# A change to a kernel

A Trainium2 kernel in raw Bass. Each change is traced through the code before it is run; then its result is given, and at the end why.

## The inputs

From the reference program:

~~~python
kernel_name = 'mk_perceiver_d1_seqx_r4_138c11'
~~~

The reference program's inputs, by name, type and shape:

~~~text
x: float32 [32, 64, 256]
ctx_1024: float32 [32, 1601, 256]
L0_xattn_Wq: float32 [256, 256]
L0_xattn_bq: float32 [256]
L0_xattn_Wk: float32 [256, 256]
L0_xattn_bk: float32 [256]
L0_xattn_Wv: float32 [256, 256]
L0_xattn_bv: float32 [256]
L0_xattn_Wp: float32 [256, 256]
L0_xattn_bp: float32 [256]
L0_attn_attn_circuit_params: float32 [16, 16]
L0_attn_ffn_circuit_params: float32 [16]
L0_attn_w1: float32 [1024, 16]
L0_attn_b1: float32 [1024]
L0_attn_w2: float32 [256, 1024]
L0_attn_b2: float32 [256]
L0_attn_gamma1: float32 [256]
L0_attn_beta1: float32 [256]
L0_attn_gamma2: float32 [256]
L0_attn_beta2: float32 [256]
L0_ffn_sg: float32 [704, 256]
L0_ffn_su: float32 [704, 256]
L0_ffn_sd: float32 [256, 704]
L0_ffn_rg: float32 [7, 704, 256]
L0_ffn_ru: float32 [7, 704, 256]
L0_ffn_rd: float32 [7, 256, 704]
L0_ffn_wr: float32 [7, 256]
L0_ffn_rb: float32 [7]
~~~

## The kernel

This version passes the check below. Parts that the changes do not touch are left out, as marked.

~~~python
import numpy as np
from contextlib import ExitStack
import concourse.bass as bass
from concourse import mybir
F32 = mybir.dt.float32
F32R = mybir.dt.float32r
ALU = mybir.AluOpType
ACT = mybir.ActivationFunctionType
AX = mybir.AxisListType
P = 128
B, SQ, D = 32, 64, 256
SK = 1601
H, HD = 16, 16
NC = D // P
PAIRS = H // 2
QK = 4
KQ = 402
SKP = QK * KQ
# ... lines 19 to 22 left out
NT = B * SQ // P
# ... lines 24 to 30 left out
HALF = PAIRS // NC
STACK = 3 * 32
PIECES = 2
COPIES = 16 * 3 * HALF
SCALE = float(HD) ** 0.5
EPS = 1e-5
FF = 1024
FC = FF // P
E, EI = 7, 704
EC = -(-EI // P)
NEXP = E + 1
TOK = B * SQ
GT = 4
NG = NT // GT
BR = 256
BJ = BR // P
TOPK = 2
NBLK = (TOPK * TOK + E * (BR - 1)) // BR
HEAD = TOK // BR // 2
NALL = NBLK + 2 * HEAD
SLOTS = NBLK * BJ
PLACES = (1 + TOPK * NT) * P
COMBINED_IN = {NALL - 3: range(0, 4), NALL - 2: range(4, 9), NALL - 1: range(9, NT)}
TWO_PI_PARTS = (6.28125, 2.0 * np.pi - 6.28125)
# ... lines 55 to 198 stand in the diff
        id_sb = sb("a_id", [P, P])
        bd = sb("a_bd", [STACK, 2, PAIRS, P], F32R)
        own = sb("a_own", [P, 2])
        tick = sb("a_tick", [P, 1])
        nmax = sb("a_nmax", [P, 2, PAIRS])
        esum, rinv = sb("a_esum", [P, 2, PAIRS]), sb("a_rinv", [P, HALF])
        scale = sb("a_sc", [P, HALF, 2, HD])
        scale_T, o_first = sb("a_sT", [P, 2 * SQ]), sb("a_os", [P, SQ])
        oT = sb("a_oT", [P, NC, P])
# ... lines 208 to 213 stand in the diff
        w_split, ctx_hi_done, ctx_split, bd_zeroed, ticked = sem("a_ws"), sem("a_ch"), sem("a_cs"), sem("a_bz"), sem("a_tk")
        kv_filled, k_hi_done, kv_copied = sem("a_kvf"), sem("a_khd"), sem("a_kvc")
        s_filled, max_ready, probs_ready = sem("a_sf"), sem("a_mr"), sem("a_pr")
        t_filled, t_copied_act, t_copied_dve = sem("a_tf"), sem("a_tca"), sem("a_tcd")
        own_set, sum_inverse, scale_ready, scale_turned, scale_copied = sem("a_ow"), sem("a_sui"), sem("a_sr"), sem("a_stu"), sem("a_sco")
        o_filled, o_scaled_done, o_normed = sem("a_of"), sem("a_od"), sem("a_on")
        y_filled, x1_biased, x1_ready, x1_summed, x1_free = sem("a_yf"), sem("a_xb"), sem("a_x1r"), sem("a_x1s"), sem("a_x1f")
# ... lines 221 to 227 stand in the diff
                for i, part in enumerate((0, 0, 1)):
                    for e in range(2):
                        r = 32 * i + HD * e
                        src = q_scr[part, :, bass.ds(n * SQ, SQ)].rearrange("(p e d) t -> e d p t", e=2, d=HD)[e]
                        sp.dma_start(bd[r:r + HD, slot, :, SQ * e:SQ * (e + 1)].bitcast(F32), src).then_inc(q_loaded, 16)
            def stack_keys(n, m, z):
                sp.wait_ge(kv_copied, STEPS * n + STEP_ORDER.index(("k", m, QK // PIECES * (z + 1) - 1)) + 1)
                cols = slice(z * SKP // PIECES, (z + 1) * SKP // PIECES)
                for j in range(HALF):
                    if z == 0 and j > 1 and not (isinstance(n, int) and n == 0):
                        sp.wait_ge(s_filled, PAIRS * (n - 1) + HALF * m + j + 1)
                    for i, part in enumerate((k_hi, k_lo, k_hi)):
                        sp.dma_start(k_st[32 * i:32 * i + 32, HALF * m + j, cols].bitcast(F32),
# ... lines 241 to 255 stand in the diff
                for b in range(2):
                    n = 2 * it + b
                    ahead = not (last and b == 1)
                    stack_keys(n, 1, 1)
                    if ahead:
                        if not (first and b == 0):
                            sp.wait_ge(s_filled, PAIRS * n)
                        fill_queries(n + 1, 1 - b)
# ... lines 264 to 267 left out
                    if b == 0 and not first:
                        sp.wait_ge(x1_free, 16 * it - 15)
                        sp.dma_start(x_t[:], x[bass.ds(it - 1, 1)].rearrange("a p d -> (a p) d")).then_inc(x_loaded, 16)
# ... lines 271 to 277 left out
                    if b == 0 and not first:
                        sp.wait_ge(x1_summed, 2 * it)
                        sp.dma_start(x1_scr[bass.ds(it - 1, 1)].rearrange("a p d -> (a p) d"), x_t[:]).then_inc(x1_free, 16)
# ... lines 281 to 285 left out
            sp.dma_start(x_t[:], x[NT - 1]).then_inc(x_loaded, 16)
            sp.wait_ge(x1_summed, 2 * NT)
            sp.dma_start(x1_scr[NT - 1], x_t[:]).then_inc(x1_free, 16)
            sp.wait_ge(x1_free, 16 * NT + 1)
        @block.gpsimd
        def _(pool):
            def split_ctx(n, s, k, src):
                nc.gpsimd.tensor_tensor(out=tick[:], in0=tick[:], in1=tick[:], op=ALU.mult).then_inc(ticked, 1)
                nc.gpsimd.tensor_copy(c_hi[:, s, k], src).then_inc(ctx_hi_done, 1)
                pool.wait_ge(ctx_hi_done, NC * (n - 1) + k + 1)
                for q in range(QK):
# ... lines 297 to 303 stand in the diff
            for k in range(NC):
                split_ctx(1, 1, k, first_ctx[:, 1, k])
            def body(it):
                for b in range(2):
                    n = 2 * it + b
                    pool.wait_ge(kv_filled, STEPS * (n + 1))
                    for k in range(NC):
                        pool.wait_ge(ctx_loaded, 16 * (NC * n + k + 1))
                        split_ctx(n + 2, b, k, raw[:])
            for it in range(NT - 1):
                body(it)
        @block.scalar
        def _(act):
            def copy_tiles(g, p, i):
                act.wait_ge(t_filled, TG * g + i + 1)
                nc.scalar.copy(pT[:, p % HALF, 4 * i:4 * i + 4, :], ps_t[:, i % 2, :].rearrange("p (t q) -> p t q", q=P)).then_inc(t_copied_act, 1)
            def exponentials(g, b, p):
                act.wait_ge(max_ready, g + 1)
# ... lines 322 to 332 stand in the diff
                    for p in range(PAIRS):
                        g = PAIRS * n + p
                        prev = not first or b > 0 or p > 0
                        if prev:
                            copy_tiles(g - 1, (p - 1) % PAIRS, 0)
                            copy_tiles(g - 1, (p - 1) % PAIRS, 1)
                            if p % HALF == 0:
                                copy_tiles(g - 1, (p - 1) % PAIRS, 2)
                        exponentials(g, b, p)
                        if prev and p % HALF > 0:
                            copy_tiles(g - 1, (p - 1) % PAIRS, 2)
            for it in range(NT):
                body(it, it == 0)
            g = PAIRS * B - 1
            for i in range(3):
                copy_tiles(g, PAIRS - 1, i)
        @block.vector
        def _(dve):
            def take_scores(g, b, p, behind):
                dve.wait_ge(s_filled, g + 1)
                if behind:
                    dve.wait_ge(t_filled, TG * (g - 1))
                nc.vector.tensor_scalar(probs[:, p % 2, :].rearrange("p (b k) -> p b k", b=QK), ps_s[:, :, 0:KQ], -1.0, None,
                                        ALU.mult, ALU.min, accum_out=nmax[:, b, p:p + 1]).then_inc(max_ready, 1)
# ... lines 357 to 378 left out
            def copy_tail(g, p):
                dve.wait_ge(t_filled, TG * (g + 1))
                nc.vector.tensor_copy(pT[0:KTL, p % HALF, KT - 1, :], ps_t[0:KTL, (TG - 1) % 2, 0:P]).then_inc(t_copied_dve, 1)
            def copy_scale(w):
                dve.wait_ge(scale_turned, w + 1)
                nc.vector.tensor_copy(scale_T[:], ps_t[:, (TG - 1) % 2, P:2 * P]).then_inc(scale_copied, 1)
            def spread_scale(w, pairs, b, h):
# ... lines 386 to 388 left out
                nc.vector.tensor_tensor(scale[:], rinv[:].unsqueeze(2).unsqueeze(3).to_broadcast([P, HALF, 2, HD]),
                                        own[:].unsqueeze(1).unsqueeze(3).to_broadcast([P, HALF, 2, HD]), ALU.mult).then_inc(scale_ready, 1)
            def normalise(w, b, h):
                dve.wait_ge(scale_copied, w + 1)
                dve.wait_ge(o_filled, w + 1)
                nc.vector.tensor_tensor(o_first[:], ps_o[:, 0:SQ], scale_T[:, 0:SQ], ALU.mult).then_inc(o_scaled_done, 1)
                nc.vector.tensor_tensor(ps_o[:, P:P + SQ], ps_o[:, SQ:P], scale_T[:, SQ:P], ALU.mult).then_inc(o_scaled_done, 1)
                dve.wait_ge(o_scaled_done, 2 * w + 2)
                nc.vector.scalar_tensor_tensor(out=oT[:, h, SQ * b:SQ * (b + 1)], in0=ps_o[:, P:P + SQ], scalar=bv_sb[:, h:h + 1],
                                               in1=o_first[:], op0=ALU.add, op1=ALU.add).then_inc(o_normed, 1)
            def residual(t):
                dve.wait_ge(x_loaded, 16 * (t + 1))
                nc.vector.tensor_tensor(x_t[:], x_t[:], bp_sb[:], ALU.add).then_inc(x1_biased, 1)
                dve.wait_ge(x1_biased, t + 1)
                dve.wait_ge(y_filled, t + 1)
                nc.vector.tensor_tensor(x_t[:], ps_t[:, 1, D:2 * D], x_t[:], ALU.add).then_inc(x1_ready, 1)
                dve.wait_ge(x1_ready, t + 1)
# ... lines 406 to 422 stand in the diff
            def body(it, first, last):
                for b in range(2):
                    n = 2 * it + b
                    ahead = not (last and b == 1)
                    for p in range(PAIRS):
# ... lines 428 to 434 left out
                        if p % HALF == 0:
                            if ahead:
                                copy_step(n + 1, 1 - b, SLOT_STEPS[p][0], ps_k)
                            if prev:
# ... lines 439 to 442 left out
                                normalise(w, of, h)
# ... lines 444 to 458 left out
        def _(pe):
# ... lines 460 to 463 left out
            def step(n, slot, s, bank):
                kind, *at = STEP_ORDER[s]
                if kind == "k":
                    m, q = at
                    for k in range(NC):
                        mm = three(bank[:, 0:KQ], [w[:, 0, k, m * P:(m + 1) * P] for w in (w_hi, w_lo)],
                                   [c[:, slot, k, q * KQ:(q + 1) * KQ] for c in (c_hi, c_lo)], k == 0, k == NC - 1)
                else:
                    for t in range(at[0], min(at[0] + 2, KT)):
                        r = rows_keys(t)
                        for k in range(NC):
                            mm = three(bank[0:r, (t % 2) * D:(t % 2 + 1) * D],
# ... lines 476 to 486 left out
            def scores(b, p):
                for q in range(QK):
                    mm = nc.tensor.matmul(ps_s[:, q, 0:KQ], bd[:, b, p, :], k_st[:, p, q * KQ:(q + 1) * KQ], start=True, stop=True)
                mm.then_inc(s_filled, 1)
            def turn(g, p, i, behind):
                if i >= 2:
                    pe.wait_ge(t_copied_act, 3 * g + i - 1)
                elif behind:
                    pe.wait_ge(t_copied_act if i == 0 else t_copied_dve, 3 * g if i == 0 else g)
                for t in range(4 * i, min(4 * i + 4, KT)):
                    r = rows_keys(t)
                    mm = nc.tensor.transpose(ps_t[0:r, i % 2, (t % 4) * P:(t % 4 + 1) * P],
                                             probs[:, p % 2, t * P:t * P + r], id_sb[:])
                mm.then_inc(t_filled, 1)
            def turn_scale(w):
                pe.wait_ge(scale_ready, w + 1)
                nc.tensor.transpose(ps_t[:, (TG - 1) % 2, P:2 * P], scale[:].rearrange("p j e d -> p (j e d)"), id_sb[:]).then_inc(scale_turned, 1)
            def weigh(g, b, h):
                pe.wait_ge(t_copied_act, 3 * g - 1)
                for t in range(KT):
# ... lines 507 to 511 left out
                    for j in range(HALF):
                        p = HALF * h + j
                        mm = nc.tensor.matmul(ps_o[32 * j:32 * j + 32, 0:P], v_sb[0:r, b, t, 32 * p:32 * p + 32], pT[0:r, j, t, :],
                                              start=(t == 0), stop=(t == KT - 1))
                mm.then_inc(o_filled, 1)
            def project_out(t):
                pe.wait_ge(o_normed, 4 * t + 4)
# ... lines 519 to 528 stand in the diff
            pe.wait_ge(kv_copied, STEPS)
            def body(it, first, last):
                for b in range(2):
# ... lines 532 to 534 left out
                    for p in range(PAIRS):
# ... lines 536 to 538 left out
                        if p % HALF == 0:
# ... lines 540 to 544 left out
                            if prev:
                                pe.wait_ge(probs_ready, g)
                                turn(g - 1, (p - 1) % PAIRS, 0, many)
                                turn(g - 1, (p - 1) % PAIRS, 1, many)
# ... lines 549 to 552 left out
                            if prev:
                                turn(g - 1, (p - 1) % PAIRS, 2, many)
# ... lines 555 to 594 left out
        self.eng, self.sem, self.n = eng, sem, 0
# ... lines 596 to 599 left out
    def wait(self, n=None):
        self.eng.wait_ge(self.sem, self.n if n is None else n)
def circuit_ffn(nc, x1_scr, x1_mv, rows, w1, b1, w2, wr, rb, ident, x2_scr, rows_scr, lg):
    with ExitStack() as ctx:
        sb = lambda n, s, d=F32: ctx.enter_context(nc.sbuf_tensor(n, s, d))
        ps = lambda n, s: ctx.enter_context(nc.psum_tensor(n, s, F32))
        sem = lambda n: ctx.enter_context(nc.semaphore(n))
# ... lines 607 to 609 left out
        stats, mv, vare, expo, rstd = sb("f_st", [P, NT, 6]), sb("f_mv", [P, NT, 2]), sb("f_va", [P, NT]), sb("f_ex", [P, NT]), sb("f_rs", [P, NT])
        scale, shift = sb("f_scl", [P, NT]), sb("f_sft", [P, NT])
# ... lines 612 to 616 left out
        wr_sb, rb_sb, id_sb = sb("f_wr", [P, NC, E]), sb("f_rb", [P, E]), sb("f_id", [P, P])
        qT, hT = sb("f_qT", [3 * HD, TOK], F32R), sb("f_hT", [P, 2, FC, 512])
        xT = sb("f_xT", [P, NT // 2, 2 * NC, P])
        ps_q, ps_h, ps_f, ps_x, ps_l = ps("f_psq", [3 * HD, 512]), ps("f_psh", [P, 2, 512]), ps("f_psf", [P, 2, 512]), ps("f_psx", [P, 2, 512]), ps("f_psl", [P, 512])
        zero = sb("f_zero", [P, D])
        zeroed, loaded, expo_set, consts_set, stored, dv = sem("f_ze"), sem("f_ld"), sem("f_es"), sem("f_cs"), sem("f_st"), sem("f_dv")
        GROUPS = ((0, 2), (2, 2), (4, 4), (8, 4), (12, 2), (14, 2))
# ... lines 624 to 627 left out
        var_done, rstd_done, scale_set, centred = ([sem(f"f_{n}{i}") for i in range(4)] for n in ("vd", "rd", "ss", "ce"))
# ... lines 629 to 633 left out
        block = ctx.enter_context(nc.Block())
# ... lines 635 to 658 left out
        tiles = lambda g: slice(GROUPS[g][0], sum(GROUPS[g]))
# ... lines 660 to 664 left out
        def _(sp):
            for g in range(len(GROUPS)):
                sp.dma_start(x1[:, tiles(g), :], x1_scr[tiles(g)].rearrange("t p d -> p t d")).then_inc(x1_loaded[g], 16)
                if g == 0:
                    for dst, src in ((row, rows), (w1_raw, w1), (id_sb, ident), (b1_sb, b1), (w2_sb, w2), (wr_sb, wr), (rb_sb, rb)):
                        sp.dma_start(dst[:], src).then_inc(loaded, 16)
            sp.wait_ge(zeroed, 1)
            sp.dma_start(rows_scr[0:P, :], zero[:]).then_inc(stored, 16)
            for g in range(len(GROUPS)):
                sp.wait_ge(x2_ready, g + 1)
                sp.dma_start(x2_scr[tiles(g)].rearrange("t p d -> p t d"), x1[:, tiles(g), :]).then_inc(stored, 16)
                sp.wait_ge(centred[3], g + 1)
                t0, n = GROUPS[g]
                for k in range(TOPK):
                    r0 = (1 + k * NT + t0) * P
                    sp.dma_start(rows_scr[r0:r0 + n * P, :].rearrange("(t p) d -> p t d", p=P), a[:, tiles(g), :]).then_inc(stored, 16)
            sp.wait_ge(stored, 16 * (1 + (1 + TOPK) * len(GROUPS)))
        @block.gpsimd
        def _(pool):
            nc.gpsimd.memset(expo[:], -0.5).then_inc(expo_set, 1)
            pool.wait_ge(expo_set, 1)
            pool.wait_ge(var_done[0], 1)
            nc.gpsimd.tensor_tensor(out=rstd[:], in0=vare[:], in1=expo[:], op=ALU.pow).then_inc(rstd_done[0], 1)
            nc.gpsimd.memset(heads[:], 0.0).then_inc(heads_zeroed, 1)
            nc.gpsimd.memset(q_heads[:], 0.0).then_inc(heads_zeroed, 1)
            nc.gpsimd.memset(zero[:], 0.0).then_inc(zeroed, 1)
            for stage, g in POOL_ORDER:
                n = int(stage[-1])
                pool.wait_ge(var_done[n], g + 1)
                nc.gpsimd.tensor_tensor(out=rstd[:, tiles(g)], in0=vare[:, tiles(g)], in1=expo[:, tiles(g)], op=ALU.pow).then_inc(rstd_done[n], 1)
# ... lines 695 to 701 left out
            def sums(g, n, src):
                for i in each(g):
                    ch(nc.vector.bn_stats(out=stats[:, i, :], in_=src[:, i, :]))
                ch.wait()
                for i in each(g):
                    ch(nc.vector.bn_aggr(out=mv[:, i, :], in_=stats[:, i, :]))
                ch.wait()
                nc.vector.tensor_scalar(vare[:, tiles(g)], mv[:, tiles(g), 1], EPS, None, ALU.add).then_inc(var_done[n], 1)
# ... lines 710 to 782 left out
        def _(act):
# ... lines 784 to 789 left out
            for stage, g in ACT_ORDER:
# ... lines 791 to 804 left out
                elif stage == "q_cos":
                    act.wait_ge(q_angle, g + 1)
                    nc.scalar.activation(q_heads[:, tiles(g), 0], qn[:, tiles(g), 0], ACT.Sin, bias=half_pi[:, 0:1], scale=-2.0 * np.pi)
                    nc.scalar.activation(qc[:, tiles(g), 1:HD], qn[:, tiles(g), 1:HD], ACT.Sin, bias=half_pi[:, 0:1],
                                         scale=-2.0 * np.pi).then_inc(q_cosines, 1)
# ... lines 810 to 828 left out
        def _(pe):
            pe.wait_ge(loaded, 16 * 7)
            pe.wait_ge(w1_split, 1)
            for stage, g in PE_ORDER:
                if stage == "turn_q":
# ... lines 834 to 837 left out
                    for j in range(n):
                        mm = nc.tensor.transpose(ps_q[:, j * P:(j + 1) * P], qt[:, t0 + j].rearrange("p s d -> p (s d)").bitcast(F32), id_sb[:])
                    mm.then_inc(qt_filled, 1)
                elif stage == "expand":
# ... lines 842 to 847 left out
                    nc.tensor.matmul(ps_h[:, i % 2, 0:n * P], w1_sb[:, j * P:(j + 1) * P], qT[:, t0 * P:(t0 + n) * P], start=True, stop=True).then_inc(h_filled, 1)
                elif stage == "contract":
# ... lines 850 to 854 left out
                    for j in range(2):
                        n = 2 * g + j - GROUPS[at][0]
                        for m in range(FC):
                            mm = nc.tensor.matmul(ps_f[:, g % 2, j * D:(j + 1) * D], hT[:, at % 2, m, n * P:(n + 1) * P], w2_sb[:, m, :],
                                                  start=(m == 0), stop=(m == FC - 1))
                    mm.then_inc(f_filled, 1)
                elif stage == "turn_x":
# ... lines 862 to 865 left out
                    for j in range(2):
                        for k in range(NC):
                            mm = nc.tensor.transpose(ps_x[:, g % 2, (NC * j + k) * P:(NC * j + k + 1) * P], a[:, 2 * g + j, k * P:(k + 1) * P], id_sb[:])
                    mm.then_inc(xt_filled, 1)
                elif stage == "logits":
                    pe.wait_ge(xt_copied, g + 1)
                    for j in range(2):
                        i = 2 * g + j
                        for k in range(NC):
                            mm = nc.tensor.matmul(ps_l[:, i * E:(i + 1) * E], xT[:, g, NC * j + k, :], wr_sb[:, k, :], start=(k == 0), stop=(k == NC - 1))
                    mm.then_inc(l_filled, 1)
def experts(nc, x2_scr, rows_scr, lg, ys_scr, wgu, wd, ident, tri, counts, out):
    with ExitStack() as ctx:
        sb = lambda n, s, d=F32: ctx.enter_context(nc.sbuf_tensor(n, s, d))
        ps = lambda n, s: ctx.enter_context(nc.psum_tensor(n, s, F32))
        sem = lambda n: ctx.enter_context(nc.semaphore(n))
        I32 = mybir.dt.int32
        acc, id_sb = sb("e_acc", [P, NT, D]), sb("e_id", [P, P])
        big = sb("e_big", [P, NT * TOPK * D], F32R)
        fetched = big[:].bitcast(F32).rearrange("p (t k d) -> p t k d", k=TOPK, d=D)
# ... lines 886 to 888 left out
        gu_raw, d_raw = sb("e_gur", [P, 2, NC, 2 * EI]), sb("e_dr", [P, 2, EC, D])
        gu_hi, gu_lo = (sb(f"e_gu{n}", [P, 2, NC, 2 * EI], F32R) for n in ("h", "l"))
        d_hi, d_lo = (sb(f"e_d{n}", [P, 2, EC, D], F32R) for n in ("h", "l"))
        silu = sb("e_sg", [P, 2, BR])
        h_hi, h_lo = (sb(f"e_h{n}", [P, 2, EC, BR], F32R) for n in ("h", "l"))
        xb = sb("e_xb", [P, 2, BJ, D])
        x_hi, x_lo = (sb(f"e_x{n}", [P, 2, NC, BR], F32R) for n in ("h", "l"))
        yb = sb("e_yb", [P, 2, BJ, D])
# ... lines 897 to 910 left out
        plan_loaded, acc_loaded = sem("e_ld"), sem("e_al")
        gu_loaded, d_loaded, rows_loaded, rows_gathered = ([sem(f"e_{n}{s}") for s in range(2)] for n in ("gl", "dl", "rl", "rg"))
        dv, exp_in, exp_done, taken_ready, ranks_filled, ranks_read, ids_ready, ticked = (
            sem("e_dv"), sem("e_ei"), sem("e_ed"), sem("e_tr"), sem("e_rf"), sem("e_rr"), sem("e_ir"), sem("e_tk"))
        high_hot, high_values, low_hot_ready, value_ready, table_filled, table_split, table_ready = (
            sem("e_hh1"), sem("e_hv"), sem("e_lh"), sem("e_vr"), sem("e_tf"), sem("e_ts"), sem("e_tbr"))
        gu_hi_done, gu_split, d_hi_done, d_split = sem("e_gh"), sem("e_gs"), sem("e_dh"), sem("e_ds")
        x_filled, x_hi_done, x_split = sem("e_xf"), sem("e_xh"), sem("e_xs")
        gu_filled, silu_done, h_done, h_hi_done, h_split = sem("e_gf"), sem("e_sd"), sem("e_hd"), sem("e_hh"), sem("e_hs")
        y_filled, y_copied, y_added = sem("e_yf"), sem("e_yc"), sem("e_ya")
        y_stored = [sem(f"e_ys{s}") for s in range(2)]
        fetched_loaded, half_combined, combined, stored = [sem(f"e_ga{q}") for q in range(NG)], sem("e_hc"), sem("e_co"), sem("e_st")
        block = ctx.enter_context(nc.Block())
        REST = EI - (EC - 1) * P
        HALVES = (slice(0, 3 * 2 * P), slice(3 * 2 * P, 2 * EI))
        LAST = HEAD + NBLK - 1
        SETS = NBLK + 2
        def shared(b):
# ... lines 929 to 937 left out
        @block.sync
        def _(sp):
            def load_rows(b, s):
                r0 = P + BR * (b if b < HEAD else b - NBLK)
                for j in range(BJ):
                    sp.dma_start(xb[:, s, j, :], rows_scr[r0 + j * P:r0 + (j + 1) * P, :]).then_inc(rows_loaded[s], 16)
            def load_gu(e, s):
                sp.dma_start(gu_raw[:, s], wgu[bass.ds(e, 1)].rearrange("a p k i -> p (a k) i")).then_inc(gu_loaded[s], 16)
            def load_d(e, s):
                sp.dma_start(d_raw[:, s], wd[bass.ds(e, 1)].rearrange("a p k i -> p (a k) i")).then_inc(d_loaded[s], 16)
# ... lines 948 to 988 left out
        def _(pool):
# ... lines 990 to 1246 left out
        def _(pe):
# ... lines 1248 to 1251 left out
            def turn_rows(b, s):
                if shared(b):
                    pe.wait_ge(rows_loaded[s], 16 * BJ * ((b if b < HEAD else b - NBLK) // 2 + 1))
                else:
                    pe.wait_ge(rows_gathered[s], 16 * BJ * ((b - HEAD) // 2 + 1))
                if b == TABLE_BLOCK + 1:
                    pe.wait_ge(table_ready, 1)
                if not (b < 2):
                    pe.wait_ge(x_split, b - 1)
                for k in range(NC):
                    for j in range(BJ):
                        mm = nc.tensor.transpose(ps_x[:, s, k * BR + j * P:k * BR + (j + 1) * P], xb[:, s, j, k * P:(k + 1) * P], id_sb[:])
                mm.then_inc(x_filled, 1)
            def gate_up(b, s, c):
# ... lines 1266 to 1269 left out
                for half in range(2 if c < EC - 1 else 1):
                    cols = slice((2 * c + half) * P, (2 * c + half + 1) * P)
                    for k in range(NC):
                        mm = three(bank[:, half * BR:(half + 1) * BR], [z[:, w, k, cols] for z in (gu_hi, gu_lo)],
# ... lines 1274 to 1279 left out
            def down(b, s):
# ... lines 1281 to 1288 left out
                for j in range(BJ):
                    for c in range(EC):
# ... lines 1291 to 1293 left out
                        mm = three(ps_y[:, s, j * D:(j + 1) * D], [z[r, s, c, j * P:(j + 1) * P] for z in (h_hi, h_lo)],
# ... lines 1295 to 1311 left out
            def fill_table():
                pe.wait_ge(low_hot_ready, 4)
                pe.wait_ge(value_ready, 1)
                for c in range(KT2):
                    mm = nc.tensor.matmul(ps_x[:, 1, 0:2 * SLOTS], low_hot[:, c, :], values[:, c, :], start=(c == 0), stop=(c == KT2 - 1))
                mm.then_inc(table_filled, 1)
            pe.wait_ge(plan_loaded, 16 * 3)
            turn_rows(0, 0)
            pe.wait_ge(taken_ready, 1)
            for d in range(NT + 1):
                mm = nc.tensor.matmul(ps_y[:, 0, 0:(NT + 1) * E], (one_sb if d else tri_sb)[:], taken[:, NT - d:2 * NT - d + 1, :].rearrange("p t e -> p (t e)"),
                                      start=(d == 0), stop=(d == NT))
            mm.then_inc(ranks_filled, 1)
            start_block(0, 0)
            for it in range(NALL // 2):
                body(it)
def build(nc, ins, out):
    def scratch(name, shape):
        return nc.dram_tensor(name, shape, F32, kind="Internal").ap()
# ... lines 1331 to 1339 stand in the diff
                        x2_scr, rows_scr, lg)
            experts(nc, x2_scr, rows_scr, lg, ys_scr, ins["wgu"], ins["wd"], ins["ident"], ins["tri"], ins["counts"], out)
def kernel(**inputs):
    import concourse.bacc as bacc
    from concourse.bass_utils import run_bass_kernel_spmd as run
    a = {k: np.asarray(v) for k, v in inputs.items()}
    chunked = lambda m: np.ascontiguousarray(m.reshape(m.shape[0] // P, P, -1).transpose(1, 0, 2))
    wide = lambda r: np.broadcast_to(r, (P,) + r.shape)
    ctx = a["ctx_1024"]
    ctx = np.concatenate([ctx, np.repeat(ctx[:, -1:], SKP - SK, axis=1)], axis=1)
    pad = EC * P - EI
    def gate_up(g, u):
        cut = EI - EI % P
        g, u = (np.concatenate([s[None], r]).transpose(0, 2, 1) for s, r in (g, u))
        whole = np.stack([z[:, :, :cut].reshape(NEXP, D, -1, P) for z in (g, u)], axis=3).reshape(NEXP, D, -1)
        w = np.concatenate([whole, g[:, :, cut:], u[:, :, cut:]], axis=2)
        return w.reshape(NEXP, NC, P, 2 * EI).transpose(0, 2, 1, 3)
    wd = np.concatenate([a["L0_ffn_sd"][None], a["L0_ffn_rd"]]).transpose(0, 2, 1)
    wd = np.pad(wd, ((0, 0), (0, pad), (0, 0))).reshape(NEXP, EC, P, D).transpose(0, 2, 1, 3)
    data = {
        "x": a["x"].reshape(NT, P, D),
        "ctxT": ctx.transpose(0, 2, 1).reshape(B, NC, P, SKP).transpose(0, 2, 1, 3),
        "wq": chunked(a["L0_xattn_Wq"].T), "bq": a["L0_xattn_bq"].reshape(NC, P).T,
        "wk": chunked(a["L0_xattn_Wk"].T), "bk": a["L0_xattn_bk"].reshape(NC, P).T,
        "wv": chunked(a["L0_xattn_Wv"].T), "bv": a["L0_xattn_bv"].reshape(NC, P).T,
        "wp": chunked(a["L0_xattn_Wp"].T),
        "rows": wide(np.stack([a["L0_xattn_bp"], a["L0_attn_gamma1"], a["L0_attn_beta1"], a["L0_attn_b2"],
# ... lines 1367 to 1369 left out
        "wgu": gate_up((a["L0_ffn_sg"], a["L0_ffn_rg"]), (a["L0_ffn_su"], a["L0_ffn_ru"])), "wd": wd,
# ... lines 1371 to 1377 left out
    ins = {}
    for name in data:
        data[name] = np.ascontiguousarray(data[name])
        ins[name] = nc.dram_tensor("in_" + name, data[name].shape, mybir.dt.from_np(data[name].dtype), kind="ExternalInput").ap()
# ... lines 1382 to 1385 left out
~~~

## The check

Each version is built for the chip and then run in the instruction-level simulator with its race detector on. The run must end, and the outputs must be finite and agree with the reference within bounds. A version can fail by a data race, a semaphore race, a deadlock, NaN or inf, wrong values, a read of memory that it has not written, or a refusal by the build. The simulator fills memory that was never written with NaN and refuses most reads of bytes that still belong to an earlier tile.

## Change 1, to the kernel above

~~~diff
--- before.py
+++ after.py
@@ -55,144 +55,30 @@
 ROUND = 12582912.0
 def rows_keys(t):
     return P if t < KT - 1 else KTL
-def project_queries(nc, x, wq, bq, ident, q_scr):
-    with ExitStack() as ctx:
-        sb = lambda n, s, d=F32: ctx.enter_context(nc.sbuf_tensor(n, s, d))
-        sem = lambda n: ctx.enter_context(nc.semaphore(n))
-        x_sb = sb("q_x", [P, NT, D])
-        wq_sb = sb("q_wq", [P, NC, D])
-        bq_sb, bq_scaled = sb("q_bq", [P, NC]), sb("q_bqs", [P, NC])
-        id_sb = sb("q_id", [P, P])
-        stats = sb("q_stats", [P, NT, 6])
-        mv = sb("q_mv", [P, NT, 2])
-        vare, expo, rstd = sb("q_vare", [P, NT]), sb("q_expo", [P, NT]), sb("q_rstd", [P, NT])
-        xT = sb("q_xT", [P, NC, TOK])
-        qT = sb("q_qT", [P, 4, 512])
-        q_hi = sb("q_hi", [P, NC, TOK], F32R)
-        q_lo = sb("q_lo", [P, NC, TOK], F32R)
-        ps_t = ctx.enter_context(nc.psum_tensor("q_pst", [P, 4, 512], F32))
-        ps_q = ctx.enter_context(nc.psum_tensor("q_psq", [P, 4, 512], F32))
-        x_loaded = [sem(f"q_xl{g}") for g in range(NG)]
-        w_loaded, stored, bias_ready = sem("q_w_loaded"), sem("q_stored"), sem("q_br")
-        stat_done, aggr_done, var_done, pow_set, pow_done, norm_done = (
-            sem("q_stat"), sem("q_aggr"), sem("q_var"), sem("q_pset"), sem("q_pow"), sem("q_norm"))
-        t_filled, t_copied, q_filled, q_biased, q_hi_done, q_split = (
-            sem("q_tf"), sem("q_tc"), sem("q_qf"), sem("q_qb"), sem("q_qh"), sem("q_qs"))
-        block = ctx.enter_context(nc.Block())
-        cols = lambda g: slice(g * 512, (g + 1) * 512)
-        @block.sync
-        def _(sp):
-            for g in range(NG):
-                sp.dma_start(x_sb[:, GT * g:GT * (g + 1), :], x[GT * g:GT * (g + 1)].rearrange("t p d -> p t d")).then_inc(x_loaded[g], 16)
-                if g == 0:
-                    for dst, src in ((id_sb, ident), (wq_sb, wq), (bq_sb, bq)):
-                        sp.dma_start(dst[:], src).then_inc(w_loaded, 16)
-            for g in range(NG):
-                sp.wait_ge(q_split, NC * (g + 1))
-                for i, part in enumerate((q_hi, q_lo)):
-                    sp.dma_start(q_scr[i].rearrange("(m p) t -> p m t", p=P)[:, :, cols(g)], part[:, :, cols(g)].bitcast(F32)).then_inc(stored, 16)
-            sp.wait_ge(stored, 32 * NG)
-        @block.gpsimd
-        def _(pool):
-            nc.gpsimd.memset(expo[:], -0.5).then_inc(pow_set, 1)
-            pool.wait_ge(pow_set, 1)
-            for g in range(NG):
-                tiles = slice(GT * g, GT * (g + 1))
-                pool.wait_ge(var_done, g + 1)
-                nc.gpsimd.tensor_tensor(out=rstd[:, tiles], in0=vare[:, tiles], in1=expo[:, tiles], op=ALU.pow).then_inc(pow_done, 1)
-        @block.vector
-        def _(dve):
-            def sums(g):
-                dve.wait_ge(x_loaded[g], 16)
-                for t in range(GT * g, GT * (g + 1)):
-                    nc.vector.bn_stats(out=stats[:, t, :], in_=x_sb[:, t, :]).then_inc(stat_done, 1)
-                for t in range(GT * g, GT * (g + 1)):
-                    dve.wait_ge(stat_done, t + 1)
-                    nc.vector.bn_aggr(out=mv[:, t, :], in_=stats[:, t, :]).then_inc(aggr_done, 1)
-                dve.wait_ge(aggr_done, GT * (g + 1))
-                tiles = slice(GT * g, GT * (g + 1))
-                nc.vector.tensor_scalar(vare[:, tiles], mv[:, tiles, 1], EPS, None, ALU.add).then_inc(var_done, 1)
-            def normalise(g):
-                dve.wait_ge(pow_done, g + 1)
-                for t in range(GT * g, GT * (g + 1)):
-                    nc.vector.tensor_scalar(x_sb[:, t, :], x_sb[:, t, :], mv[:, t, 0:1], rstd[:, t:t + 1],
-                                            ALU.subtract, ALU.mult).then_inc(norm_done, 1)
-            def lower(g):
-                for m in range(NC):
-                    i = NC * g + m
-                    dve.wait_ge(q_hi_done, i + 1)
-                    nc.vector.tensor_tensor(q_lo[:, m, cols(g)], qT[:, i % 4, :], q_hi[:, m, cols(g)].bitcast(F32), ALU.subtract).then_inc(q_split, 1)
-            sums(0)
-            dve.wait_ge(w_loaded, 48)
-            nc.vector.tensor_scalar(bq_scaled[:], bq_sb[:], SCALE, None, ALU.mult).then_inc(bias_ready, 1)
-            for g in range(NG):
-                if g < NG - 1:
-                    sums(g + 1)
-                normalise(g)
-                if g > 0:
-                    lower(g - 1)
-            lower(NG - 1)
-        @block.scalar
-        def _(act):
-            act.wait_ge(bias_ready, 1)
-            def copy_rows(g):
-                for k in range(NC):
-                    i = NC * g + k
-                    act.wait_ge(t_filled, i + 1)
-                    nc.scalar.copy(xT[:, k, cols(g)], ps_t[:, i % 4, :]).then_inc(t_copied, 1)
-            copy_rows(0)
-            for g in range(NG):
-                if g < NG - 1:
-                    copy_rows(g + 1)
-                for m in range(NC):
-                    i = NC * g + m
-                    act.wait_ge(q_filled, i + 1)
-                    if i >= 4:
-                        act.wait_ge(q_split, i - 3)
-                    nc.scalar.activation(qT[:, i % 4, :], ps_q[:, i % 4, :], ACT.Identity, bias=bq_scaled[:, m:m + 1], scale=SCALE).then_inc(q_biased, 1)
-                    act.wait_ge(q_biased, i + 1)
-                    nc.scalar.copy(q_hi[:, m, cols(g)], qT[:, i % 4, :]).then_inc(q_hi_done, 1)
-        @block.tensor
-        def _(pe):
-            pe.wait_ge(w_loaded, 48)
-            def turn(g):
-                pe.wait_ge(norm_done, GT * (g + 1))
-                for k in range(NC):
-                    i = g * NC + k
-                    if i >= 4:
-                        pe.wait_ge(t_copied, i - 3)
-                    for j in range(GT):
-                        mm = nc.tensor.transpose(ps_t[:, i % 4, j * P:(j + 1) * P],
-                                                 x_sb[:, GT * g + j, k * P:(k + 1) * P], id_sb[:])
-                    mm.then_inc(t_filled, 1)
-            turn(0)
-            for g in range(NG):
-                if g < NG - 1:
-                    turn(g + 1)
-                pe.wait_ge(t_copied, NC * (g + 1))
-                for m in range(NC):
-                    i = g * NC + m
-                    if i >= 4:
-                        pe.wait_ge(q_biased, i - 3)
-                    for k in range(NC):
-                        mm = nc.tensor.matmul(ps_q[:, i % 4, :], wq_sb[:, k, m * P:(m + 1) * P],
-                                              xT[:, k, cols(g)], start=(k == 0), stop=(k == NC - 1))
-                    mm.then_inc(q_filled, 1)
-def cross_attention(nc, ctxT, x, q_scr, wk, bk, wv, bv, wp, rows, ident, x1_scr, x1_mv):
+def cross_attention(nc, ctxT, x, q_scr, wq, bq, wk, bk, wv, bv, wp, rows, ident, x1_scr, x1_mv):
     with ExitStack() as ctx:
         sb = lambda n, s, d=F32: ctx.enter_context(nc.sbuf_tensor(n, s, d))
         ps = lambda n, s: ctx.enter_context(nc.psum_tensor(n, s, F32))
         sem = lambda n: ctx.enter_context(nc.semaphore(n))
         raw = sb("a_raw", [P, SKP])
+        wq_sb = raw[:, 0:NC * D].rearrange("p (k d) -> p k d", k=NC)
         c_hi, c_lo = sb("a_chi", [P, 2, NC, SKP], F32R), sb("a_clo", [P, 2, NC, SKP], F32R)
         k_hi, k_lo = sb("a_khi", [P, SKP], F32R), sb("a_klo", [P, SKP], F32R)
+        with ExitStack() as early:
+            sbe = lambda n, s, d=F32: early.enter_context(nc.sbuf_tensor(n, s, d))
+            x_sb, xT = sbe("q_x", [P, NT, D]), sbe("q_xT", [P, NC, TOK])
+            q_hi, q_lo = sbe("q_hi", [P, 2, NC, 512], F32R), sbe("q_lo", [P, 2, NC, 512], F32R)
         k_st = sb("a_kst", [STACK, PAIRS, SKP], F32R)
         v_sb = sb("a_v", [P, 2, KT, D])
+        qT = v_sb[:, 1].rearrange("p t d -> p (t d)")[:, 0:4 * 512].rearrange("p (i t) -> p i t", i=4)
         probs = sb("a_probs", [P, 2, SKP])
         pT = sb("a_pT", [P, HALF, KT, P])
         first_ctx = pT[:].rearrange("p j t q -> p (j t q)")[:, 0:2 * NC * SKP].rearrange("p (s k c) -> p s k c", s=2, k=NC)
         w_raw = probs[:, 0, 0:2 * NC * D].rearrange("p (w k d) -> p w k d", w=2, k=NC)
         w_hi, w_lo = sb("a_whi", [P, 2, NC, D], F32R), sb("a_wlo", [P, 2, NC, D], F32R)
+        stats, mv = sb("q_stats", [P, NT, 6]), sb("q_mv", [P, NT, 2])
+        vare, expo, rstd = sb("q_vare", [P, NT]), sb("q_expo", [P, NT]), sb("q_rstd", [P, NT])
+        bq_sb, bq_scaled = sb("q_bq", [P, NC]), sb("q_bqs", [P, NC])
         bk_sb, bv_sb = sb("a_bk", [P, NC]), sb("a_bv", [P, NC])
         wp_sb = sb("a_wp", [P, NC, D])
         bp_sb = sb("a_bp", [P, D])
@@ -208,6 +94,12 @@
         x_t = sb("a_x", [P, D])
         x_stats = sb("a_xst", [P, 6])
         ps_s, ps_t, ps_o, ps_k = ps("a_pss", [P, QK, 512]), ps("a_pst", [P, 2, 512]), ps("a_pso", [P, 512]), ps("a_psk", [P, 512])
+        x_all_loaded = [sem(f"q_xl{g}") for g in range(NG)]
+        wq_loaded, stored, bias_ready = sem("q_w_loaded"), sem("q_stored"), sem("q_br")
+        stat_done, aggr_done, var_done, pow_set, pow_done, norm_done = (
+            sem("q_stat"), sem("q_aggr"), sem("q_var"), sem("q_pset"), sem("q_pow"), sem("q_norm"))
+        q_rows_filled, q_rows_copied, q_filled, q_biased, q_hi_done, q_split = (
+            sem("q_tf"), sem("q_tc"), sem("q_qf"), sem("q_qb"), sem("q_qh"), sem("q_qs"))
         w_loaded, w_hi_done, ctx0_hi_done, ctx0_split = sem("a_wl"), sem("a_wh"), sem("a_c0"), sem("a_c0s")
         const_loaded, first_loaded, ctx_loaded, q_loaded, x_loaded = sem("a_cl"), sem("a_fl"), sem("a_ctxl"), sem("a_ql"), sem("a_xl")
         stacked = [[sem(f"a_st{m}{z}") for z in range(PIECES)] for m in range(NC)]
@@ -221,7 +113,9 @@
         block = ctx.enter_context(nc.Block())
         first_banks = [ps_k[:]] + [ps_s[:, i, :] for i in range(QK)]
         bank_of = lambda s: ps_o if s % 2 else ps_k
-        CONSTS = 5
+        CONSTS = 4
+        tokens = lambda g: slice(g * 512, (g + 1) * 512)
+        row_bank = lambda i: (ps_t[:, 0, :], ps_t[:, 1, :], ps_o[:], ps_k[:])[i % 4]
         @block.sync
         def _(sp):
             def fill_queries(n, slot):
@@ -241,15 +135,33 @@
                                      part[32 * j:32 * j + 32, cols].bitcast(F32)).then_inc(stacked[m][z], 16)
             def load_ctx(n, k):
                 sp.dma_start(raw[:], ctxT[bass.ds(n, 1), :, k, :].rearrange("a p s -> p (a s)")).then_inc(ctx_loaded, 16)
+            def load_x(g):
+                sp.dma_start(x_sb[:, GT * g:GT * (g + 1), :], x[GT * g:GT * (g + 1)].rearrange("t p d -> p t d")).then_inc(x_all_loaded[g], 16)
+            def store_queries(g):
+                sp.wait_ge(q_split, NC * (g + 1))
+                for i, part in enumerate((q_hi, q_lo)):
+                    sp.dma_start(q_scr[i].rearrange("(m p) t -> p m t", p=P)[:, :, tokens(g)], part[:, g % 2].bitcast(F32)).then_inc(stored, 16)
+            load_x(0)
+            for dst, src in ((id_sb[:], ident), (wq_sb, wq), (bq_sb[:], bq)):
+                sp.dma_start(dst, src).then_inc(wq_loaded, 16)
+            load_x(1)
             sp.dma_start(w_raw[:, 0], wk).then_inc(w_loaded, 16)
             sp.dma_start(w_raw[:, 1], wv).then_inc(w_loaded, 16)
             sp.dma_start(first_ctx[:, 0], ctxT[0]).then_inc(first_loaded, 16)
-            for dst, src in ((bk_sb[:], bk), (bv_sb[:], bv), (wp_sb[:], wp), (bp_sb[:], rows[:, 0]), (id_sb[:], ident)):
+            load_x(2)
+            load_x(3)
+            for dst, src in ((bk_sb[:], bk), (bv_sb[:], bv), (wp_sb[:], wp), (bp_sb[:], rows[:, 0])):
                 sp.dma_start(dst, src).then_inc(const_loaded, 16)
-            sp.wait_ge(bd_zeroed, 1)
-            fill_queries(0, 0)
+            store_queries(0)
             sp.wait_ge(first_loaded, 16)
             sp.dma_start(first_ctx[:, 1], ctxT[1]).then_inc(first_loaded, 16)
+            store_queries(1)
+            sp.wait_ge(bd_zeroed, 1)
+            sp.wait_ge(stored, 32 * 2)
+            fill_queries(0, 0)
+            store_queries(2)
+            store_queries(3)
+            sp.wait_ge(stored, 32 * NG)
             for m, z in ((0, 0), (0, 1), (1, 0)):
                 stack_keys(0, m, z)
             def body(it, first, last):
@@ -297,7 +209,13 @@
                     cols = slice(q * KQ, (q + 1) * KQ)
                     last = nc.gpsimd.tensor_tensor(out=c_lo[:, s, k, cols], in0=src[:, cols], in1=c_hi[:, s, k, cols].bitcast(F32), op=ALU.subtract)
                 last.then_inc(ctx_split, 1)
+            nc.gpsimd.memset(expo[:], -0.5).then_inc(pow_set, 1)
             nc.gpsimd.memset(bd[:].bitcast(F32), 0.0).then_inc(bd_zeroed, 1)
+            pool.wait_ge(pow_set, 1)
+            for g in range(NG):
+                tiles = slice(GT * g, GT * (g + 1))
+                pool.wait_ge(var_done, g + 1)
+                nc.gpsimd.tensor_tensor(out=rstd[:, tiles], in0=vare[:, tiles], in1=expo[:, tiles], op=ALU.pow).then_inc(pow_done, 1)
             nc.gpsimd.memset(tick[:], 0.0).then_inc(ticked, 1)
             pool.wait_ge(ticked, 1)
             pool.wait_ge(first_loaded, 32)
@@ -322,11 +240,32 @@
                 pr = probs[:, p % 2, 0:SK]
                 nc.scalar.activation(pr, pr, ACT.Exp, bias=nmax[:, b, p:p + 1], scale=-1.0,
                                      accum_out=esum[:, b, p:p + 1]).then_inc(probs_ready, 1)
-            act.wait_ge(w_loaded, 32)
-            nc.scalar.copy(w_hi[:], w_raw).then_inc(w_hi_done, 1)
-            act.wait_ge(first_loaded, 16)
-            for k in range(NC):
-                nc.scalar.copy(c_hi[:, 0, k, :], first_ctx[:, 0, k, :]).then_inc(ctx0_hi_done, 1)
+            def copy_rows(g):
+                for k in range(NC):
+                    i = NC * g + k
+                    act.wait_ge(q_rows_filled, i + 1)
+                    nc.scalar.copy(xT[:, k, tokens(g)], row_bank(i)).then_inc(q_rows_copied, 1)
+            act.wait_ge(bias_ready, 1)
+            copy_rows(0)
+            for g in range(NG):
+                if g == 0:
+                    act.wait_ge(w_loaded, 32)
+                    nc.scalar.copy(w_hi[:], w_raw).then_inc(w_hi_done, 1)
+                if g < NG - 1:
+                    copy_rows(g + 1)
+                for m in range(NC):
+                    i = NC * g + m
+                    act.wait_ge(q_filled, i + 1)
+                    if i >= 4:
+                        act.wait_ge(q_split, i - 3)
+                    nc.scalar.activation(qT[:, i % 4, :], ps_s[:, i % 4, :], ACT.Identity, bias=bq_scaled[:, m:m + 1], scale=SCALE).then_inc(q_biased, 1)
+                    act.wait_ge(q_biased, i + 1)
+                    if g > 1 and m == 0:
+                        act.wait_ge(stored, 32 * (g - 1))
+                    nc.scalar.copy(q_hi[:, g % 2, m, :], qT[:, i % 4, :]).then_inc(q_hi_done, 1)
+                if 0 < g <= NC:
+                    act.wait_ge(first_loaded, 16)
+                    nc.scalar.copy(c_hi[:, 0, g - 1, :], first_ctx[:, 0, g - 1, :]).then_inc(ctx0_hi_done, 1)
             def body(it, first):
                 for b in range(2):
                     n = 2 * it + b
@@ -406,17 +345,49 @@
                 nc.vector.bn_stats(out=x_stats[:], in_=x_t[:]).then_inc(x1_summed, 1)
                 dve.wait_ge(x1_summed, 2 * t + 1)
                 nc.vector.bn_aggr(out=x1_mv[:, t, :], in_=x_stats[:]).then_inc(x1_summed, 1)
+            def sums(g):
+                dve.wait_ge(x_all_loaded[g], 16)
+                for t in range(GT * g, GT * (g + 1)):
+                    nc.vector.bn_stats(out=stats[:, t, :], in_=x_sb[:, t, :]).then_inc(stat_done, 1)
+                for t in range(GT * g, GT * (g + 1)):
+                    dve.wait_ge(stat_done, t + 1)
+                    nc.vector.bn_aggr(out=mv[:, t, :], in_=stats[:, t, :]).then_inc(aggr_done, 1)
+                dve.wait_ge(aggr_done, GT * (g + 1))
+                tiles = slice(GT * g, GT * (g + 1))
+                nc.vector.tensor_scalar(vare[:, tiles], mv[:, tiles, 1], EPS, None, ALU.add).then_inc(var_done, 1)
+            def normalise_rows(g):
+                dve.wait_ge(pow_done, g + 1)
+                for t in range(GT * g, GT * (g + 1)):
+                    nc.vector.tensor_scalar(x_sb[:, t, :], x_sb[:, t, :], mv[:, t, 0:1], rstd[:, t:t + 1],
+                                            ALU.subtract, ALU.mult).then_inc(norm_done, 1)
+            def lower(g):
+                for m in range(NC):
+                    i = NC * g + m
+                    dve.wait_ge(q_hi_done, i + 1)
+                    nc.vector.tensor_tensor(q_lo[:, g % 2, m, :], qT[:, i % 4, :], q_hi[:, g % 2, m, :].bitcast(F32), ALU.subtract).then_inc(q_split, 1)
+            sums(0)
+            dve.wait_ge(wq_loaded, 48)
+            nc.vector.tensor_scalar(bq_scaled[:], bq_sb[:], SCALE, None, ALU.mult).then_inc(bias_ready, 1)
             nc.vector.memset(own[:], 0.0).then_inc(own_set, 1)
             dve.wait_ge(own_set, 1)
             nc.vector.memset(own[0:SQ, 0:1], 1.0).then_inc(own_set, 1)
             nc.vector.memset(own[SQ:P, 1:2], 1.0).then_inc(own_set, 1)
             nc.vector.memset(x_t[:], 0.0).then_inc(x1_free, 1)
             dve.wait_ge(own_set, 3)
-            dve.wait_ge(w_hi_done, 1)
-            nc.vector.tensor_tensor(w_lo[:], w_raw, w_hi[:].bitcast(F32), ALU.subtract).then_inc(w_split, 1)
-            for k in range(NC):
-                dve.wait_ge(ctx0_hi_done, k + 1)
-                nc.vector.tensor_tensor(c_lo[:, 0, k, :], first_ctx[:, 0, k, :], c_hi[:, 0, k, :].bitcast(F32), ALU.subtract).then_inc(ctx0_split, 1)
+            for g in range(NG):
+                if g < NG - 1:
+                    sums(g + 1)
+                normalise_rows(g)
+                if g == 1:
+                    dve.wait_ge(w_hi_done, 1)
+                    nc.vector.tensor_tensor(w_lo[:], w_raw, w_hi[:].bitcast(F32), ALU.subtract).then_inc(w_split, 1)
+                if g > 0:
+                    lower(g - 1)
+                if g > 1:
+                    k = g - 2
+                    dve.wait_ge(ctx0_hi_done, k + 1)
+                    nc.vector.tensor_tensor(c_lo[:, 0, k, :], first_ctx[:, 0, k, :], c_hi[:, 0, k, :].bitcast(F32), ALU.subtract).then_inc(ctx0_split, 1)
+            lower(NG - 1)
             dve.wait_ge(const_loaded, 16 * CONSTS)
             for s in range(STEPS):
                 copy_step(0, 0, s, first_banks[s % (QK + 1)])
@@ -519,10 +490,35 @@
                 for e in range(NC):
                     mm = nc.tensor.matmul(ps_t[:, 1, D:2 * D], oT[:, e, :], wp_sb[:, e, :], start=(e == 0), stop=(e == NC - 1))
                 mm.then_inc(y_filled, 1)
+            def turn_rows(g):
+                pe.wait_ge(norm_done, GT * (g + 1))
+                for k in range(NC):
+                    i = g * NC + k
+                    if i >= 4:
+                        pe.wait_ge(q_rows_copied, i - 3)
+                    for j in range(GT):
+                        mm = nc.tensor.transpose(row_bank(i)[:, j * P:(j + 1) * P], x_sb[:, GT * g + j, k * P:(k + 1) * P], id_sb[:])
+                    mm.then_inc(q_rows_filled, 1)
+            pe.wait_ge(wq_loaded, 48)
+            turn_rows(0)
+            for g in range(NG):
+                if g < NG - 1:
+                    turn_rows(g + 1)
+                pe.wait_ge(q_rows_copied, NC * (g + 1))
+                for m in range(NC):
+                    i = g * NC + m
+                    if i >= 4:
+                        pe.wait_ge(q_biased, i - 3)
+                    for k in range(NC):
+                        mm = nc.tensor.matmul(ps_s[:, i % 4, :], wq_sb[:, k, m * P:(m + 1) * P],
+                                              xT[:, k, tokens(g)], start=(k == 0), stop=(k == NC - 1))
+                    mm.then_inc(q_filled, 1)
             pe.wait_ge(const_loaded, 16 * CONSTS)
             pe.wait_ge(w_split, 1)
             pe.wait_ge(ctx0_split, NC)
             for s in range(STEPS):
+                if 1 <= s <= QK:
+                    pe.wait_ge(q_biased, NC * NG - QK + s)
                 if s > QK:
                     pe.wait_ge(kv_copied, s - QK)
                 step(0, 0, s, first_banks[s % (QK + 1)])
@@ -1331,9 +1327,8 @@
     q_scr = scratch("q_scr", [2, D, TOK])
     x1_scr, x2_scr = (scratch(n, [NT, P, D]) for n in ("x1_scr", "x2_scr"))
     rows_scr, ys_scr = scratch("rows_scr", [PLACES, D]), scratch("ys_scr", [PLACES + SLOTS * P, D])
-    project_queries(nc, ins["x"], ins["wq"], ins["bq"], ins["ident"], q_scr)
     with nc.sbuf_tensor("x1_mv", [P, NT, 2], F32) as x1_mv:
-        cross_attention(nc, ins["ctxT"], ins["x"], q_scr, ins["wk"], ins["bk"], ins["wv"], ins["bv"], ins["wp"],
+        cross_attention(nc, ins["ctxT"], ins["x"], q_scr, ins["wq"], ins["bq"], ins["wk"], ins["bk"], ins["wv"], ins["bv"], ins["wp"],
                         ins["rows"], ins["ident"], x1_scr, x1_mv)
         with nc.sbuf_tensor("logits", [P, NT, E], F32) as lg:
             circuit_ffn(nc, x1_scr, x1_mv, ins["rows"], ins["w1"], ins["b1"], ins["w2"], ins["wr"], ins["rb"], ins["ident"],
~~~

### Trace

1. The hunks, in diff order:
 - `project_queries` goes, with its Block. `cross_attention` takes `wq`, `bq`. New views: `wq_sb` in `raw`, `qT` in `v_sb[:, 1]`. `x_sb`, `xT`, `q_hi`, `q_lo` sit in an `early` stack freed before `k_st`. `q_hi`/`q_lo` shrink to two slots.
 - Semaphores `x_all_loaded`, `wq_loaded`, `stored`, `q_*` arrive.
 - `CONSTS` 5 to 4; `tokens`; `row_bank` over `ps_t` 0/1, `ps_o`, `ps_k`.
 - sync: `load_x`, `store_queries`, and a new order around `fill_queries(0, 0)`.
 - gpsimd: `expo`, `rstd`. scalar: `copy_rows` and the query loop, mixed with the weight and context copies. vector: `sums`, `normalise_rows`, `lower`. tensor: `turn_rows`, query matmuls in `ps_s`, a `q_biased` wait before steps 1 to 4.
 - `build`: the call.

2. Aliasing with `k_st`. Early bytes per partition: `x_sb` 16*256*4 = 16384, `xT` 16384, `q_hi` and `q_lo` 8192 each, in all 49152. `k_st` is 8*1608*4 = 51456, so it covers all of them. Its first writer is `stack_keys`, after `sp.wait_ge(stored, 32 * NG)` = 128, when all eight stores have landed. The last store follows `q_split` 8, which follows `q_hi_done`, `q_biased` and `q_filled` 8, so the PE has finished with `xT` and `x_sb`. Closed.

3. `wq_sb` takes 512 of the 1608 floats of `raw`. `load_ctx` overwrites `raw` only in code after the 128 wait, which follows `q_filled` 8. Closed. `qT` needs 2048 floats of 13*256 = 3328 in slot 1 of `v_sb`. The startup steps copy to slot 0; slot 1 is written in the vector body, after `lower(NG-1)`, the last reader. Closed.

4. Space. In bytes: raw 6432; c_hi+c_lo 51456; k_hi+k_lo 12864; k_st 51456; v 26624; probs 12864; pT 26624; w_hi+w_lo 8192; wp 2048; bp 1024; id 512; bd 8192; scale 512; scale_T 512; o_first 256; oT 1024; x_t 1024. Sum 211616. Small ones: own 8, tick 4, nmax 64, esum 64, rinv 16, x_stats 24, bk 8, bv 8, in all 196. `x1_mv` adds 128. New: stats 384, mv 128, three of 64, bq pair 16, in all 720. Total 212660. The Trainium skill's SBUF page gives about 208 KiB = 212992 usable. The margin is narrow; rounding each tensor to 32 bytes would add 172. It fits, narrowly.

5. PSUM. `ps_s` 4 banks + `ps_t` 2 + `ps_o` + `ps_k` = 8. Row banks: i=4 waits `q_rows_copied` 1, i=7 waits 4, each the copy of the bank's prior use. Query banks: i=4 waits `q_biased` 1. Does step 0 on `ps_k` meet a live read? The PE has already waited `q_rows_copied` 8. Steps 1 to 4 on `ps_s` banks 0 to 3 wait `q_biased` 8-4+s = 5 to 8; bank s-1 is last read by activation i = 3+s, whose count is 4+s. This closes exactly.

6. Deadlock. DVE g=0: `sums(1)`, `normalise_rows(0)`. PE turns group 0, ACT copies it, then `w_hi`, then `copy_rows(1)`, which needs `normalise_rows(1)`; that stands before DVE's wait on `w_hi_done`. `lower(0)` needs `q_hi_done` 2, which ACT g=0 gives. ACT g=1 needs `normalise_rows(2)`, after `lower(0)`; then it gives `ctx0_hi_done` 1. DVE g=2 does `lower(1)` and waits 1. ACT g=2 needs `normalise_rows(3)` in DVE g=3, free by then. ACT i=6 waits `q_split` 3 from `lower(1)`. gpsimd's `rstd` loop waits only for `var_done`. SP's `store_queries(1)` needs `q_split` 4, and `bd_zeroed` comes from a memset with no dependency. No cycle.

7. Same-engine reads. `bn_aggr` waits `stat_done`, `vare` waits `aggr_done`, ACT waits `q_biased` i+1 before copying `qT`. `normalise_rows` reads `mv` after `aggr_done`. `rstd` waits `pow_done`. `bq_scaled` is guarded by `bias_ready`. `id_sb` now arrives under `wq_loaded` 48, which the PE waits; four constant DMAs match `CONSTS = 4`. Closed.

8. DRAM. `fill_queries(0, 0)` reads tokens 0 to 63, written by `store_queries(0)`. SP waits `stored` 64 with exactly four stores (4*16) issued, so that count is complete. Later fills follow the wait for 128. Closed.

9. Slot reuse of `q_hi`/`q_lo`. Group 2 reuses slot 0. ACT has `if g > 1 and m == 0: act.wait_ge(stored, 32 * (g - 1))`, so g=2 waits 32 and g=3 waits 64. For g=3: SP issues group 2's stores only after its own wait for 64, so 64 means groups 0 and 1 have landed. Exact.

10. For g=2: can the count 32 come from other stores than group 0's? SP issues `store_queries(0)` (2 DMAs, 32), waits `first_loaded` 16, issues the context load, then `store_queries(1)` after `q_split` 4. No wait on `stored` stands between them. `q_split` 4 comes from `lower(1)`, which needs only `q_hi_done` 4 from ACT g=1. ACT then does `copy_rows(3)`, `q_filled` 5 and `q_split` 1, none of which requires the first stores to have completed. So four stores of 16 can be in flight when ACT waits for 32.

11. Does the queue order save it? The Trainium skill's DMA page states that completion is not FIFO per issuing engine, and warns that two DMAs in flight on one semaphore can fill each other's count. So `stored` >= 32 may be met partly by group 1's increments while a group 0 store still reads slot 0. ACT's copy into `q_hi[:, 0, 0, :]`, and after it `lower(2)` into `q_lo[:, 0]`, would then overwrite it. The first fault is the ambiguous wait; the data overlap follows from it.

12. Does the surrounding code stay exact elsewhere? `x_all_loaded` has one semaphore per group, and SP waits `first_loaded` 16 before its second load, so ACT's wait for 16 there is exact. For `q_loaded`, fills 0 and 1 have no printed completion wait between them, and the PE's wait is in lines left out; whether that pattern is tolerated cannot be settled. The checker might accept `stored` too, if it orders DMAs of one queue or judges by timing.

13. Weighing. Aliases, banks, space and progress all close. The open fault is ACT's wait for 32 on `stored` at g=2, a partial count with four DMAs possibly in flight. The forecast is a semaphore race there, with a real chance that the checker accepts same-queue stores.

Verdict before the run: it fails with a semaphore race (chance of passing: 40 in 100).

### Result

The version failed with a semaphore race.

~~~text
SemaphoreRace: Activation (I-2861) waits for semaphore $105 q_stored >= 32, which can be met by SP (I-67) (incremented it to 16), SP (I-68) (incremented it to 32) and also by SP (I-72) (incremented it to 48), SP (I-73) (incremented it to 64): on hardware the wait may pass after either.
~~~

## Trying a fix

Steps 10 and 11 found it. I-2861 is ACT's g=2 `stored` wait for 32; I-67 and I-68 are `store_queries(0)`, I-72 and I-73 `store_queries(1)`. Group 1's increments must follow group 0's. One SP wait orders them; ACT's g=3 wait for 64 is already protected likewise.

~~~diff
--- before.py
+++ after.py
@@ -156,4 +156,5 @@
             sp.wait_ge(first_loaded, 16)
             sp.dma_start(first_ctx[:, 1], ctxT[1]).then_inc(first_loaded, 16)
+            sp.wait_ge(stored, 32)
             store_queries(1)
             sp.wait_ge(bd_zeroed, 1)
~~~

SP now issues group 1's stores only after both increments of group 0 have landed, so 32 has one meaning for ACT. Both earlier stores are already issued, so the wait needs no later event and cannot close a cycle. No count, tensor or semaphore is added. What remains is a second fault hidden by the first, such as the early tensors under `k_st` or the query fill beside the later stores to disjoint tokens. Chance of passing: 82 in 100.

The patched version passed the check.

The pass confirms that the SP wait for 32 removes the ambiguous count behind ACT's wait; the patched version was not run on a chip. It cures the fault and keeps the whole change. It gives up one overlap: group 1's stores now wait until group 0's stores have landed. What follows them on SP already waited for both groups, through the wait for 64. The wait for 64 before `fill_queries(0, 0)` needs no mending, nor does the last one for 128.

## Why change 1 failed

The rule is in the message and on the Trainium skill's DMA page: completion is not FIFO per issuing engine, so a partial count on a semaphore shared by DMAs in flight does not say which of them landed. An increment that a wait does not count is safe once it is ordered after the wait, or after the increments that the wait counted. The repair supplies the second order.

Before the change, `q_hi` and `q_lo` held all of `TOK`, no slot was reused, and the only wait on `stored` was SP's for all eight stores, `32 * NG`.

A chip could be harmed (not run): ACT may overwrite `q_hi[:, 0]`, and `lower(2)` then `q_lo[:, 0]`, while a group 0 store still reads them, so wrong queries would reach `q_scr`.

The trace in hindsight. Steps 10 and 11 decided it. Recounted, the space sum of 212660, the `ps_s` bank waits of 5 to 8, and the waits for 64 at g = 3 and for 128 at the end hold. The result settles step 12's doubt whether the checker accepts a partial count on `stored` when the stores in flight come from one queue: it does not. That step's remark on `q_loaded` rested on left-out lines; the patched version leaves that pattern as it was and passes, which does not show what those lines hold.

To carry over. When a buffer shrinks to reused slots and a new wait asks for part of a DMA semaphore's total, count every DMA that may be in flight on it at that moment. Unless the wait takes the whole count issued, give each slot's DMAs their own semaphore, or order the later DMAs after the completion of the earlier ones or after the wait itself. Here the issuing engine's wait for the earlier DMAs does it.
